# A change to a kernel

A Trainium2 kernel in raw Bass. Each change is traced through the code before it is run; then its result is given, and at the end why.

## The inputs

The reference program's inputs, by name, type and shape:

~~~text
L0_attn_hidden_states: float32 [1, 2048, 128]
L0_attn_Wq: float32 [128, 128]
L0_attn_Wk: float32 [128, 128]
L0_attn_Wv: float32 [128, 128]
L0_attn_Wg: float32 [128, 128]
L0_attn_Wo: float32 [128, 128]
L0_attn_lepe_w: float32 [128, 1, 5]
L0_attn_lepe_b: float32 [128]
L0_ffn_Wqkv: float32 [6, 128, 3072]
L0_ffn_q_scale: float32 [6, 64]
L0_ffn_k_scale: float32 [6, 64]
L0_ffn_Wo: float32 [6, 1024, 128]
L0_ffn_ln_g: float32 [6, 128]
L0_ffn_ln_b: float32 [6, 128]
L0_ffn_W1: float32 [6, 128, 682]
L0_ffn_b1: float32 [6, 682]
L0_ffn_W2: float32 [6, 341, 128]
L0_ffn_b2: float32 [6, 128]
~~~

## The kernel

This version passes the check below. Parts that the changes do not touch are left out, as marked.

~~~python
from contextlib import ExitStack
import concourse.bass as bass
import numpy as np
from concourse import mybir
F32 = mybir.dt.float32
F32R = mybir.dt.float32r
BF16 = mybir.dt.bfloat16
ALU = mybir.AluOpType
ACT = mybir.ActivationFunctionType
AX = mybir.AxisListType
P = 128
S = 2048
D = 128
T = 256
G = S // T
C = T // P
NCH = S // P
T1 = 512
G1 = S // T1
C1 = T1 // P
W = 32
NW = P // W
DEPTH = 6
N = DEPTH * G
H = 16
DH = 64
HALF = DH // 2
HQ = 4
HP = H // 2
INNER = H * DH
F = 341
FT = [(0, 128), (128, 128), (256, 85)]
KEYS = 2 * W
H1, DK = 8, 16
KLEPE = 5
NEG = -1e25
TINY = 1e-24
LN_EPS = 1e-5
QK_SCALE = 8.0
LG, LB, B1A, B1G, B2 = 0, 1, 2, 5, 8
VB, KB, QB = 0, 1, 2
HIGH = ("whv_done", "whk_done", "whq_done")
LOW = ("wlv_done", "wlk_done", "wlq_done")
PTB, WO, NORM, FF = 4, 5, 6, 7
SCHEDULE = """a_vs0 a_v0 a_vs1 b_lnq a_sqy0 a_sqx0 b_rcq a_v1 a_mx0 a_rot0 a_x0 a_my0 b_sub0 b_rq w_h1 b_scale0 a_sqy1
    b_max0 c_xs b_exp0 a_mx1 a_rot1 a_y0 c_xb b_nrm0 c_zsq a_sqx1 a_halo a_xs+1 a_my1 c_rs b_sum0 b_s0 b_scale1
    a_lnk b_rqt b_s1 a_sqy2 a_x1 b_pto0 b_sub1 c_zh a_rh a_y1 c_wo c_zl b_s2 c_mu b_s3 c_var a_norm0 a_x2 b_pto1
    a_rl a_rck a_y2 b_pt0 b_exp1 a_rot2 a_sqx2 b_max1 b_oto0 c_zn a_mx2 a_my2 b_sum1 c_gelu0 b_pt1 b_att0 b_nrm1
    b_att1 c_h0 w_l0 a_sp0 a_rot3 a_kn0 w_h0 a_xh+1 a_sp1 b_wo a_kn1 a_xl+1 a_x3 a_sqy3 b_pto2 a_y3 b_pt2 c_hm0
    c_h1 a_mx3 a_my3 w_l1 b_att2 c_hm1 c_gelu1 b_xb a_sqx3 b_pt3 c_h2 b_pto3 c_hm2 a_norm1 c_gelu2 b_att3 c_wh
    c_wl w_h2 c_fin c_down w_l2 b_oto1""".split()
LAG = {"w": 0, "a": 0, "b": 1, "c": 2}
def part(token):
    name, plus = (token[:-2], 1) if token.endswith("+1") else (token, 0)
    return name.rstrip("0123456789"), int(name[-1]) if name[-1].isdigit() else 0, LAG[token[0]] - plus
def run(parts, tail):
    for it in range(-1, N + 2):
        for name, i, lag in map(part, SCHEDULE):
            if name in parts and 0 <= it - lag < N:
                parts[name](it - lag, i)
        if it >= N:
            for g in range(G - 2) if it == N else (G - 2, G - 1):
                tail(g)
# ... lines 64 to 75 left out
    both = lambda a: np.concatenate([a, a], 1)
# ... lines 77 to 85 left out
    mask = np.where(np.stack([first, seen, np.roll(first, W, 0)], 1), 0.0, NEG)
    ind = np.zeros((P, W), f32)
    sel = np.zeros((P, HQ, P), f32)
# ... lines 89 to 102 left out
def program(nc, a):
    with ExitStack() as ctx:
        def sb(name, shape, dt=F32):
            return ctx.enter_context(nc.sbuf_tensor(name, shape, dt))
        def sem(name):
            return ctx.enter_context(nc.semaphore(name))
        ps = ctx.enter_context(nc.psum_tensor("ps", [P, 8, 512], F32))
        XA = sb("XA", [P, 1 + S])
        XB = sb("XB", [P, 1 + 2 * T])
        rope = sb("rope", [P, 2, 4, T])
        wh = sb("wh", [P, 3 * INNER], F32R)
        wl = sb("wl", [P, 3 * INNER], F32R)
        wo = sb("wo", [P, HP, D])
        w1h = sb("w1h", [P, 2 * F], F32R)
        w1l = sb("w1l", [P, 2 * F], F32R)
        w2 = sb("w2", [P, 3, D])
        veca = sb("veca", [P, 2, 4])
        vecc = sb("vecc", [P, 2, 9])
        Kt = sb("Kt", [P, 2, HQ, T])
        Kb = sb("Kb", [P, HP, T])
        Kh = sb("Kh", [P, HP, W])
        Qtb = sb("Qtb", [P, 2, 2, HQ, T])
        UV = sb("UV", [P, 2, 4, 2 * T])
        sq = sb("sq", [P, 2, 2, 2 * T])
        xs = sb("xs", [P, T])
        xh = sb("xh", [P, 2, T], F32R)
        xl = sb("xl", [P, 2, T], F32R)
        raw = sb("raw", [P, 3 * INNER])
        w1raw = sb("w1raw", [P, 2 * F])
        Vs = sb("Vs", [P, 2, C, 512])
        V2 = sb("V2", [P, 2, 4 * C, 512])
        E = sb("E", [P, C, HP, 2, KEYS])
        PT = sb("PT", [P, HP, P])
        OT = sb("OT", [P, C, HP, P])
        R = sb("R", [P, 2, T])
        Rh = sb("Rh", [P, T], F32R)
        Rl = sb("Rl", [P, T], F32R)
        rq = sb("rq", [P, C, HQ, HQ])
        mx = sb("mx", [P, C, H])
        rs = sb("rs", [P, C, H])
        ri = sb("ri", [P, C, H])
        zs = sb("zs", [P, T])
        zr = sb("zr", [P, T])
        zh = sb("zh", [P, T], F32R)
        zl = sb("zl", [P, T], F32R)
        hid = sb("hid", [P, 3, T])
        mask = sb("mask", [P, 3, KEYS], BF16)
        identb = sb("identb", [P, P], BF16)
        ident = sb("ident", [P, P])
        ind = sb("ind", [P, W])
        sel = sb("sel", [P, HQ, P], F32R)
        mean = sb("mean", [P, P])
        cen = sb("cen", [P, P])
        ln256 = sb("ln256", [P, 1])
        eps = sb("eps", [P, 1])
        zq = hid[:, 0, :]
        hf = D // 2
        V2flat = V2[:, :, :, :].rearrange("p a w n -> p (a w n)")
        xt = V2flat[:, 0:S].rearrange("p (c n) -> p c n", c=NCH)
        xn = V2flat[:, S:2 * S].rearrange("p (c n) -> p c n", c=NCH)
        vT = V2flat[:, 2 * S:3 * S + KLEPE - 1]
        xr = raw[:, 0:S].rearrange("p (c n) -> p c n", c=NCH)
        Qt = Qtb[:, 0, :, :, :]
        Qb = Qtb[:, 1, :, :, :].rearrange("p h j t -> p (h j) t")
        Qflat = Qtb[:, :, :, :, :].rearrange("p a h j t -> p (a h j t)")
        qT = Qflat[:, 0:S]
        wb = Qflat[:, S:S + 5 * P]
        kvs = Qflat[:, S + 5 * P:S + 6 * P]
        ksb = Qflat[:, S + 6 * P:S + 7 * P]
        blk = Qflat[:, S + 7 * P:S + 8 * P]
        lw = Qflat[:, S + 8 * P:S + 8 * P + KLEPE + 1]
        ksum = Qflat[:, S + 8 * P + 8:S + 8 * P + 9]
        vsum = Qflat[:, S + 8 * P + 9:S + 8 * P + 10]
        rope1 = rope[:, 0, :, :].rearrange("p i t -> p (i t)")[:, 0:NCH * 2 * DK].rearrange("p (c a n) -> p c a n", c=NCH, a=2)
        stats = E[:, 0, 0:4, :, :].rearrange("p j r n -> p (j r n)")[:, 0:6 * NCH].rearrange("p (c n) -> p c n", c=NCH)
        mv = E[:, 0, 4:8, :, :].rearrange("p j r n -> p (j r n)")[:, 0:2 * NCH].rearrange("p (c n) -> p c n", c=NCH)
        rstd1 = OT[:, 0, 0, 0:NCH]
        sqf = sq[:, :, :, :].rearrange("p a b n -> p (a b) n")
        Kst = Kt[:, :, :, :].rearrange("p h q t -> p (h q) t")
        SEMS = """const_in x_in b1_in scratch_out out_done
            bn_done mv_done rs1_done xn_done xT_done qkv1_done u1_done qk1_done v1_done kv_done kvs_done
            qT_done vTp_done vT_done f1_done cv_done o1_done y1_done x1_done memset_done pool_set sel_done
            tab_in w_in w1_in veca_in wo_in w2_in vecc_in whv_done whk_done whq_done wlv_done wlk_done wlq_done w1h_done w1l_done xa_done xs_done xh_done xl_done
            vproj_done vs_done v2_in v2_halo k_in q_in proj_done sq_done mul_done rot_done norm_done rc_done ln_done r_done
            rh_done rl_done rkb_done khat_done k_halo rqt_done rq_done s_done e_done m_done sub_done p_done rs_done
            ri_done pt_done pts_done pn_done o_done ots_done wo_done xb_done cb_done z_act mu_done
            zsq_done var_done zln_done rstd_done zn_done zb_done zh_done zl_done h_done gelu_done hm_done w2_done
            fin_done fin_sum""".split()
        s = {name: sem(name) for name in SEMS}
        block = ctx.enter_context(nc.Block())
        @block.sync
        def _(e):
# ... lines 195 to 203 left out
            def weights_a(l):
                if l:
                    for low in LOW:
                        e.wait_ge(s[low], l)
                    e.wait_ge(s["mul_done"], (l - 1) * G * 16)
                e.dma_start(raw[:, :], a["Wqkv"][l]).then_inc(s["w_in"], 16)
                e.dma_start(veca[:, l % 2, :], a["veca"][l]).then_inc(s["veca_in"], 16)
            def weights_b(l):
                if l:
                    e.wait_ge(s["wo_done"], l * G * C)
                e.dma_start(wo[:, :, :], a["Wo2"][l]).then_inc(s["wo_in"], 16)
            def weights_c(l):
                if l:
                    e.wait_ge(s["w1l_done"], l)
                    e.wait_ge(s["xa_done"], l * G)
                e.dma_start(w1raw[:, :], a["W1"][l]).then_inc(s["w1_in"], 16)
                e.dma_start(vecc[:, l % 2, :], a["vecc"][l]).then_inc(s["vecc_in"], 16)
            def weights_d(l):
                if l:
                    e.wait_ge(s["w2_done"], l * G)
                e.dma_start(w2[:, :, :], a["W2"][l]).then_inc(s["w2_in"], 16)
            def tables(m):
                if m:
                    e.wait_ge(s["tab_in"], m * 16)
                if m >= 2:
                    e.wait_ge(s["mul_done"], (m - 1) * 16)
                e.dma_start(rope[:, m % 2, :, :], a["c_rope"][m % G]).then_inc(s["tab_in"], 16)
            def windows(m):
# ... lines 232 to 236 left out
                for r in range(2):
# ... lines 238 to 240 left out
                    for w in range(NW - 1):
                        e.dma_start(V2[r * DH:r * DH + W, m % 2, C * w + C:C * w + 2 * C, :],
                                    Vs[w * W:(w + 1) * W, r, :, :]).then_inc(s["v2_in"], 16)
                    e.dma_start(V2[r * DH:r * DH + W, m % 2, 1, :], Vs[P - W:P, r, 0, :]).then_inc(s["v2_in"], 16)
            def halo(m):
                e.wait_ge(s["v2_in"], (m + 1) * 256)
                if m:
                    e.wait_ge(s["o_done"], (m - 1) * C + 1)
                for r in range(2):
                    e.dma_start(V2[r * DH:r * DH + W, 1 - m % 2, 0, :],
                                V2[r * DH + W:(r + 1) * DH, m % 2, 4 * C - 1, :]).then_inc(s["v2_halo"], 16)
            def keys(m):
                e.wait_ge(s["khat_done"], m * 2 + 2)
                e.wait_ge(s["k_halo"], m + 1)
                if m:
                    e.wait_ge(s["s_done"], m * C)
                for hq in range(HQ):
                    for half in range(2):
                        p0, j0 = hq // 2 * DH + half * W, hq % 2 * HQ
                        e.dma_start(Kb[p0:p0 + W, j0:j0 + HQ, :],
                                    Kt[hq * W:(hq + 1) * W, half, :, :]).then_inc(s["k_in"], 16)
            def queries(m):
                e.wait_ge(s["rot_done"], m * 8 + 8)
                if m:
                    e.wait_ge(s["s_done"], m * C)
                for hq in range(HQ):
                    for half in range(2):
                        p0, j0 = hq // 2 * DH + half * W, hq % 2 * HQ
                        e.dma_start(Qb[p0:p0 + W, j0:j0 + HQ, :],
                                    Qt[hq * W:(hq + 1) * W, half, :, :]).then_inc(s["q_in"], 16)
# ... lines 271 to 303 left out
        def _(e):
            def mm(out, lhsT, rhs, start=True, stop=True, **kw):
                return e.matmul(out, lhsT, rhs, start=start, stop=stop, **kw)
            def mm3(out, hi, lo, mh, ml, start=True, stop=True):
                mm(out, hi, mh, start, False)
                mm(out, lo, mh, False, False)
                return mm(out, hi, ml, False, stop)
            e.wait_ge(s["const_in"], 64)
            e.wait_ge(s["memset_done"], 6)
            for g in range(G1):
                for c in range(C1):
                    e.wait_ge(s["xn_done"], g * C1 + c + 1)
                    ins = e.transpose(ps[:, g, c * P:(c + 1) * P], xn[:, g * C1 + c, :], ident[:, :])
                ins.then_inc(s["xT_done"], 1)
            e.wait_ge(s["b1_in"], 16 * 8)
            def kv_sums(c):
                e.wait_ge(s["qk1_done"], c + 1)
                e.wait_ge(s["v1_done"], c + 1)
                b = c % 2
                k_t = UV[:, b, 1, P:2 * P]
                v_t = sqf[:, b, 0:P]
                mm(ps[:, 2, 0:P + 1], k_t, sqf[:, b, 0:P + 1], c == 0, c == NCH - 1)
                mm(ps[:, 3, 0:1], v_t, sqf[:, b, P:P + 1], c == 0, c == NCH - 1)
                if c >= 4 and c % 2 == 0:
                    e.wait_ge(s["qT_done"], c // 2 - 1)
                e.transpose(ps[:, 4 + (c // 2) % 2, (c % 2) * P:(c % 2 + 1) * P], UV[:, b, 1, 0:P],
                            ident[:, :]).then_inc(s["kv_done"], 1)
            e.wait_ge(s["xa_done"], G)
            for c in range(NCH):
# ... lines 333 to 335 left out
                mm(ps[:, c % 2, 0:2 * P], XA[:, 1 + c * P:1 + (c + 1) * P], wb[:, 0:2 * P])
                mm(ps[:, 6 + c % 2, 0:P], XA[:, 1 + c * P:1 + (c + 1) * P], wb[:, 2 * P:3 * P]).then_inc(s["qkv1_done"], 1)
                if c >= 1:
                    kv_sums(c - 1)
# ... lines 340 to 342 left out
            for g in range(G1):
                if g >= 2:
                    e.wait_ge(s["vT_done"], g - 1)
                mm(ps[:, g % 2, :], wb[:, 2 * P:3 * P], XA[:, 1 + g * T1:1 + (g + 1) * T1]).then_inc(s["vTp_done"], 1)
            e.wait_ge(s["kvs_done"], 4)
            e.wait_ge(s["qT_done"], NCH // 2)
            for g in range(G1):
                if g >= 1:
                    e.wait_ge(s["o1_done"], g)
                mm(ps[:, 4, :], wb[:, 3 * P:4 * P], XA[:, 1 + g * T1:1 + (g + 1) * T1])
                mm(ps[:, 5, :], kvs, qT[:, g * T1:(g + 1) * T1])
                mm(ps[:, 6, :], ksb, qT[:, g * T1:(g + 1) * T1]).then_inc(s["f1_done"], 1)
                e.wait_ge(s["o1_done"], g + 1)
                if g >= 1:
                    e.wait_ge(s["x1_done"], g)
                for c in range(C1):
                    ins = mm(ps[:, 7, c * P:(c + 1) * P], sqf[:, 3, c * P:(c + 1) * P], wb[:, 4 * P:5 * P])
                ins.then_inc(s["y1_done"], 1)
            e.wait_ge(s["x1_done"], G1)
            e.wait_ge(s["sel_done"], 4)
            def a_v(m, c):
                xs = slice(c * P, (c + 1) * P)
                if c == 0:
                    e.wait_ge(s["xl_done"], m + 1)
                if c == 0 and m % G == 0:
                    e.wait_ge(s["wlv_done"], m // G + 1)
                for r in range(2):
                    if c == 1:
                        e.wait_ge(s["vs_done"], m * 4 + r + 1)
                    elif m and r == 0:
                        e.wait_ge(s["sq_done"], m * 8)
                    elif m:
                        e.wait_ge(s["mul_done"], m * 16)
                    cols = slice(VB * INNER + r * 512, VB * INNER + (r + 1) * 512)
                    mm3(ps[:, r, :], xh[:, m % 2, xs], xl[:, m % 2, xs], wh[:, cols], wl[:, cols]).then_inc(s["vproj_done"], 1)
            def project(m, p, half):
                for i in range(2):
                    c0 = (KB if p < 2 else QB) * INNER + half * 512 + (2 * (p % 2) + i) * P
                    ins = mm3(ps[:, half, i * T:(i + 1) * T], wh[:, c0:c0 + P], wl[:, c0:c0 + P], xh[:, m % 2, :],
                              xl[:, m % 2, :])
                ins.then_inc(s["proj_done"], 1)
            def a_x(m, p):
                if p % 2 == 0 and m % G == 0:
                    e.wait_ge(s[LOW[KB + p // 2]], m // G + 1)
                if p == 0:
                    e.wait_ge(s["vs_done"], m * 4 + 3)
                elif p == 3:
                    e.wait_ge(s["khat_done"], m * 2 + 1)
                else:
                    e.wait_ge(s["sq_done"], m * 8 + 2 * p)
                project(m, p, 0)
            def a_y(m, p):
                if p == 0:
                    e.wait_ge(s["vs_done"], m * 4 + 4)
                elif p == 3:
                    e.wait_ge(s["khat_done"], m * 2 + 2)
                else:
                    e.wait_ge(s["mul_done"], m * 16 + 4 * p)
                project(m, p, 1)
            def a_norm(m, side):
                e.wait_ge(s["sq_done"], m * 8 + 4 * side + 4)
                if side:
                    e.wait_ge(s["rc_done"], m * 2 + 1)
                elif m:
                    e.wait_ge(s["rq_done"], m)
                for half in range(2):
                    for q in range(HQ):
                        ins = mm(ps[q * W:(q + 1) * W, NORM, side * T:(side + 1) * T], ind[:, :],
                                 sq[:, q // 2, half, q % 2 * T:(q % 2 + 1) * T], half == 0, half == 1,
                                 tile_position=(0, q * W))
                ins.then_inc(s["norm_done"], 1)
            def a_sp(m, b):
                e.wait_ge(s["rl_done"], m + 1)
                if b == 0:
                    e.wait_ge(s["sq_done"], m * 8 + 6)
                else:
                    e.wait_ge(s["mul_done"], m * 16 + 12)
                for i in range(2):
                    out = ps[:, b, i * T:(i + 1) * T]
                    mm(out, sel[:, 2 * b + i, :], Rh[:, :], True, False)
                    ins = mm(out, sel[:, 2 * b + i, :], Rl[:, :], False, True)
                ins.then_inc(s["rkb_done"], 1)
            def b_rqt(n, _):
                e.wait_ge(s["r_done"], n * 2 + 2)
                for c in range(C):
                    ins = e.transpose(ps[:, NORM, T + c * P:T + (c + 1) * P], R[:, 1, c * P:(c + 1) * P], ident[:, :])
                ins.then_inc(s["rqt_done"], 1)
            def b_s(n, i):
                c, heads = i // 2, range(i % 2 * HQ, i % 2 * HQ + HQ)
                chosen = 0 if n % G == 0 and c == 0 else 1
                if i % 2 == 0:
                    if i == 2:
                        e.wait_ge(s["e_done"], n * C + c)
                    elif n:
                        e.wait_ge(s["ots_done"], n * 4)
                    for r in range(2):
                        if i == 0 and r == 1:
                            e.wait_ge(s["k_in"], n * 128 + 128)
                        for w in range(NW):
                            g = (w + r) % NW
                            rows, v = slice(g * W, (g + 1) * W), chosen if chosen else 2 * r
                            mm(ps[w * W:(w + 1) * W, 2 + r, :].rearrange("p (j k) -> p j k", j=HP), identb[rows, rows],
                               mask[rows, v:v + 1, :].broadcast_to([W, HP, KEYS]), True, False, skip_group_check=True,
                               tile_position=(g * W, w * W))
                if i == 0:
                    e.wait_ge(s["q_in"], n * 128 + 128)
                for h in heads:
                    for r in range(2):
                        for w in range(NW):
                            c0 = c * P + w * W
                            rows = slice(r * DH, (r + 1) * DH)
                            spans = [(Kb[rows, h, c0 - W:c0 + W], 0, KEYS)] if c0 else [
                                (Kh[rows, h, :], 0, W), (Kb[rows, h, 0:W], W, KEYS)]
                            for k, k0, k1 in spans:
                                ins = mm(ps[w * W:(w + 1) * W, 2 + r, h * KEYS + k0:h * KEYS + k1], Qb[rows, h, c0:c0 + W],
                                         k, False, True, skip_group_check=True, tile_position=(r * DH, w * W))
                if i % 2:
                    ins.then_inc(s["s_done"], 1)
            def b_pt(n, i):
                c = i // 2
                if i % 2 == 0:
                    e.wait_ge(s["pn_done"], n * C + c + 1)
                if n or i:
                    e.wait_ge(s["pts_done"], n * 4 + i)
                for h in range(HQ):
                    if i == 1 and h == HQ - 1:
                        e.wait_ge(s["v2_in"], n * 256 + 256)
                    ins = e.transpose(ps[:, PTB, h * P:(h + 1) * P], E[:, c, i % 2 * HQ + h, :, :], ident[:, :])
                ins.then_inc(s["pt_done"], 1)
            def b_att(n, i):
                c, heads = i // 2, range(i % 2 * HQ, i % 2 * HQ + HQ)
                if i == 0:
                    e.wait_ge(s["e_done"], n * C + C)
                elif i == 2:
                    e.wait_ge(s["ots_done"], n * 4 + 2)
                if i % 2 == 0:
                    mm(ps[:, 2, 0:1], identb[:, :], identb[:, 0:1])
                e.wait_ge(s["pts_done"], n * 4 + i + 1)
                for h in heads[::2]:
                    for w in range(NW):
                        for r, h in ((0, h), (1, h + 1), (0, h + 1), (1, h)):
                            rows = slice(r * DH, (r + 1) * DH)
                            ins = mm(ps[h % 2 * DH:(h % 2 + 1) * DH, 2 + r, h // 2 * P + w * W:h // 2 * P + (w + 1) * W],
                                     V2[rows, n % 2, C * w + c, h * DH:(h + 1) * DH], PT[rows, h, w * W:(w + 1) * W],
                                     tile_position=(r * DH, h % 2 * DH))
                if i % 2:
                    ins.then_inc(s["o_done"], 1)
            def out_proj(n, c):
                if c == 0 and n % G == 0:
                    e.wait_ge(s["wo_in"], n // G * 16 + 16)
                if c:
                    e.wait_ge(s["xb_done"], n * C + 1)
                elif n:
                    e.wait_ge(s["zn_done"], n)
                e.wait_ge(s["ots_done"], n * 4 + 2 * c + 2)
                for h in range(HP):
                    ins = mm(ps[:, WO, 0:P], wo[:, h, :], OT[:, c, h, :], h == 0, h == HP - 1)
                ins.then_inc(s["wo_done"], 1)
            def b_wo(n, _):
                out_proj(n, 0)
            def c_wo(j, _):
                out_proj(j, 1)
            def c_mu(j, _):
                e.wait_ge(s["z_act"], j * 2 + 2)
                mm(ps[:, WO, 0:T], cen[:, :], zs[:, :]).then_inc(s["mu_done"], 1)
            def c_var(j, _):
                e.wait_ge(s["zsq_done"], j + 1)
                mm(ps[:, WO, T:2 * T], mean[:, :], zq[:, :]).then_inc(s["var_done"], 1)
            def c_h(j, i):
                f0, width = FT[i]
# ... lines 513 to 519 left out
                for r, c0 in ((0, F + f0), (1, f0)):
                    ins = mm3(ps[0:width, FF, r * T:(r + 1) * T], w1h[:, c0:c0 + width], w1l[:, c0:c0 + width], zh[:, :],
                              zl[:, :])
                ins.then_inc(s["h_done"], 1)
            def c_down(j, _):
                e.wait_ge(s["hm_done"], j * 3 + 3)
                if j % G == 0:
                    e.wait_ge(s["w2_in"], j // G * 16 + 16)
                for i, (_, width) in enumerate(FT):
                    ins = mm(ps[:, FF, 0:T], w2[0:width, i, :], hid[0:width, i, :], i == 0, i == 2)
                ins.then_inc(s["w2_done"], 1)
            def tail(g):
                e.wait_ge(s["xa_done"], DEPTH * G + g + 1)
                if g >= 2:
                    e.wait_ge(s["fin_sum"], g - 1)
                else:
                    e.wait_ge(s["sq_done"], N * 8)
                    e.wait_ge(s["mul_done"], N * 16)
                for c in range(C):
                    ins = e.transpose(ps[:, g % 2, c * P:(c + 1) * P], XA[:, 1 + g * T + c * P:1 + g * T + (c + 1) * P],
                                      ident[:, :])
                ins.then_inc(s["fin_done"], 1)
            run({"a_v": a_v, "a_x": a_x, "a_y": a_y, "a_norm": a_norm, "a_sp": a_sp, "b_rqt": b_rqt, "b_s": b_s, "b_pt": b_pt,
                 "b_att": b_att, "b_wo": b_wo, "c_wo": c_wo, "c_mu": c_mu, "c_var": c_var, "c_h": c_h,
                 "c_down": c_down}, tail)
        @block.vector
        def _(e):
# ... lines 547 to 556 left out
                e.wait_ge(s["bn_done"], c + 1)
                e.bn_aggr(mv[:, c, :], stats[:, c, :]).then_inc(s["mv_done"], 1)
            e.wait_ge(s["mv_done"], NCH)
            e.tensor_scalar(rstd1, mv[:, :, 1], LN_EPS, None, ALU.add).then_inc(s["mv_done"], 1)
            e.wait_ge(s["rs1_done"], 2)
            for c in range(NCH):
                e.tensor_scalar(xn[:, c, :], xt[:, c, :], mv[:, c, 0:1], rstd1[:, c:c + 1], ALU.subtract,
                                ALU.mult).then_inc(s["xn_done"], 1)
            e.wait_ge(s["const_in"], 64)
            e.tensor_copy(sel[:, :, :], Kst[:, 0:HQ, 0:P]).then_inc(s["sel_done"], 1)
            e.tensor_copy(mask[:, :, :], Kst[:, 0:3, P:P + KEYS]).then_inc(s["sel_done"], 1)
            e.tensor_copy(identb[:, :], ident[:, :]).then_inc(s["sel_done"], 1)
            e.tensor_scalar(cen[:, :], ident[:, :], -1.0 / D, None, ALU.add).then_inc(s["sel_done"], 1)
            for g in range(G1):
                e.wait_ge(s["xT_done"], g + 1)
                e.tensor_copy(XA[:, 1 + g * T1:1 + (g + 1) * T1], ps[:, g, :]).then_inc(s["xa_done"], 2)
            e.wait_ge(s["b1_in"], 16 * 8)
            hd = DK // 2
            for c in range(NCH):
                e.wait_ge(s["qkv1_done"], c + 1)
                if c >= 2:
                    e.wait_ge(s["qk1_done"], c - 1)
                src = ps[:, c % 2, 0:2 * P].rearrange("p (h d) -> p h d", d=DK)
                u = UV[:, c % 2, 0, 0:2 * P].rearrange("p (h d) -> p h d", d=DK)
                v = UV[:, c % 2, 0, 2 * P:4 * P].rearrange("p (h d) -> p h d", d=DK)
# ... lines 582 to 623 left out
            def multiply(m, p, half):
                side, l = p // 2, m // G
                for i in range(2):
                    slot, table = ((0, 0), (1, 1), (2, 1), (3, 0))[2 * half + i]
                    t0 = (2 if side == 0 else 0) + table
                    e.scalar_tensor_tensor(UV[:, p % 2, slot, :].rearrange("p (i t) -> p i t", i=2),
                                           ps[:, half, :].rearrange("p (i t) -> p i t", i=2),
                                           veca[:, l % 2, 2 * side + half:2 * side + half + 1],
                                           rope[:, m % 2, t0:t0 + 1, :].broadcast_to([P, 2, T]), ALU.mult,
                                           ALU.mult).then_inc(s["mul_done"], 1)
            def a_mx(m, p):
                if p == 0:
                    e.wait_ge(s["tab_in"], m * 16 + 16)
                if p == 0 and m % G == 0:
                    e.wait_ge(s["veca_in"], m // G * 16 + 16)
                if m or p >= 2:
                    e.wait_ge(s["rot_done"], m * 8 + 2 * p - 2)
                e.wait_ge(s["proj_done"], m * 8 + 2 * p + 1)
                multiply(m, p, 0)
            def a_my(m, p):
                e.wait_ge(s["sq_done"], m * 8 + 2 * p + 1)
                multiply(m, p, 1)
            def clamp(step, side):
                e.wait_ge(s["norm_done"], step * 2 + side + 1)
                if step and side == 0:
                    e.wait_ge(s["rl_done"], step)
                elif step:
                    e.wait_ge(s["rqt_done"], step)
                e.tensor_scalar(R[:, side, :], ps[:, NORM, side * T:(side + 1) * T], TINY, None,
                                ALU.max).then_inc(s["rc_done"], 1)
            def a_rck(m, _):
                clamp(m, 0)
            def b_rcq(n, _):
                clamp(n, 1)
            def a_kn(m, b):
                e.wait_ge(s["rkb_done"], m * 2 + b + 1)
                e.wait_ge(s["rot_done"], m * 8 + 2 * b + 2)
                k = Kt[:, :, 2 * b:2 * b + 2, :]
                r = ps[:, b:b + 1, :].rearrange("p o (i t) -> p o i t", i=2)
                e.tensor_tensor(k, r.broadcast_to([P, 2, 2, T]), k, ALU.mult).then_inc(s["khat_done"], 1)
            def b_rq(n, _):
                e.wait_ge(s["rqt_done"], n + 1)
                rqt = ps[:, NORM, T:T + C * P].rearrange("p (c q r) -> p c r q", c=C, q=HQ)
                e.tensor_scalar(rq[:, :, :, :], rqt[:, :, 0:HQ, :], QK_SCALE, None, ALU.mult).then_inc(s["rq_done"], 1)
            def heads(x):
                return x.rearrange("p j r k -> p (j r) k")
            def b_scale(n, c):
                e.wait_ge(s["s_done"], n * C + c + 1)
                e.wait_ge(s["rq_done"], n + 1)
                if n:
                    e.wait_ge(s["pt_done"], (n - 1) * 4 + 2 * c + 2)
                by_row = rq[:, c].rearrange("p h q -> p (h q)").rearrange("p (r j) -> p r j", r=2)
                e.tensor_tensor(E[:, c].rearrange("p j r k -> p r j k"),
                                ps[:, 2:4, :].rearrange("p r (j k) -> p r j k", k=KEYS),
                                by_row.unsqueeze(3).broadcast_to([P, 2, HP, KEYS]), ALU.mult).then_inc(s["e_done"], 1)
            def b_max(n, c):
                e.wait_ge(s["e_done"], n * C + c + 1)
                e.tensor_reduce(mx[:, c], heads(E[:, c]), AX.X, ALU.max).then_inc(s["m_done"], 1)
            def b_sum(n, c):
                e.wait_ge(s["p_done"], n * C + c + 1)
                e.tensor_reduce(rs[:, c], heads(E[:, c]), AX.X, ALU.add).then_inc(s["rs_done"], 1)
                e.wait_ge(s["rs_done"], n * C + c + 1)
                e.reciprocal(ri[:, c], rs[:, c]).then_inc(s["ri_done"], 1)
            def residual(n, c):
                e.wait_ge(s["wo_done"], n * C + c + 1)
                x0 = 1 + n % 2 * T + c * P
                e.tensor_tensor(XB[:, x0:x0 + P], ps[:, WO, 0:P], XA[:, n % G * T + c * P + 1:n % G * T + (c + 1) * P + 1],
                                ALU.add).then_inc(s["xb_done"], 1)
                if c == 0 and n % G == 0:
                    e.memset(XB[:, 0:1], 0.0).then_inc(s["cb_done"], 1)
                elif c == 0 and n % 2 == 0:
                    e.wait_ge(s["xb_done"], n * C)
                    e.tensor_copy(XB[:, 0:1], XB[:, 2 * T:2 * T + 1]).then_inc(s["cb_done"], 1)
            def b_xb(n, _):
                residual(n, 0)
            def c_xb(j, _):
                residual(j, 1)
            def c_zn(j, _):
                e.wait_ge(s["rstd_done"], j + 1)
                if j % G == 0:
                    e.wait_ge(s["vecc_in"], j // G * 16 + 16)
                e.scalar_tensor_tensor(zs[:, :], ps[:, WO, 0:T], vecc[:, j // G % 2, LG:LG + 1], zr[:, :], ALU.mult,
                                       ALU.mult).then_inc(s["zn_done"], 1)
            def c_hm(j, i):
                width = FT[i][1]
                e.wait_ge(s["gelu_done"], j * 3 + i + 1)
                e.scalar_tensor_tensor(hid[0:width, i, :], ps[0:width, FF, T:2 * T],
                                       vecc[0:width, j // G % 2, B1A + i:B1A + i + 1], hid[0:width, i, :], ALU.add,
                                       ALU.mult).then_inc(s["hm_done"], 1)
            def c_fin(j, _):
                e.wait_ge(s["w2_done"], j + 1)
                e.wait_ge(s["xs_done"], min(j + 2, N) * 2)
                x0 = 1 + j % 2 * T
                e.scalar_tensor_tensor(XA[:, j % G * T + 1:j % G * T + T + 1], ps[:, FF, 0:T],
                                       vecc[:, j // G % 2, B2:B2 + 1], XB[:, x0:x0 + T], ALU.add,
                                       ALU.add).then_inc(s["xa_done"], 1)
            def tail(g):
                e.wait_ge(s["scratch_out"], 32)
                e.wait_ge(s["fin_done"], g + 1)
                xg = xr[:, g * C:(g + 1) * C, :]
                e.tensor_tensor(xg, ps[:, g % 2, 0:T].rearrange("p (c n) -> p c n", c=C), xg, ALU.add).then_inc(s["fin_sum"], 1)
# ... lines 725 to 728 left out
        def _(e):
            def act(out, in_, f=ACT.Copy, **kw):
                return e.activation(out, in_, f, **kw)
            def logarithm_and_exponential():
                e.preload_act_table_set("natural_log_exp_and_others")
# ... lines 734 to 740 left out
            def high_parts(i):
                o = slice(i * INNER, (i + 1) * INNER)
                act(wh[:, o], raw[:, o]).then_inc(s[HIGH[i]], 1)
# ... lines 744 to 746 left out
            def q_transposed(pr):
                e.wait_ge(s["kv_done"], 2 * pr + 2)
                act(qT[:, pr * 2 * P:(pr + 1) * 2 * P], ps[:, 4 + pr % 2, 0:2 * P]).then_inc(s["qT_done"], 1)
# ... lines 750 to 762 left out
            def w_h(k, i):
                l = k // G + 1
                if k % G == G - 1 and l < DEPTH:
                    e.wait_ge(s["w_in"], l * 16 + 16)
                    if i == VB:
                        e.wait_ge(s["vproj_done"], k * 4 + 4)
                    else:
                        e.wait_ge(s["proj_done"], k * 8 + 4 * i)
                    high_parts(i)
            def c_wh(j, _):
                l = j // G + 1
                if j % G == G - 1 and l < DEPTH:
                    e.wait_ge(s["w1_in"], l * 16 + 16)
                    e.wait_ge(s["h_done"], j * 3 + 3)
                    act(w1h[:, :], w1raw[:, :]).then_inc(s["w1h_done"], 1)
            def a_xs(m, _):
                x0 = m % G * T
                e.wait_ge(s["xa_done"], m + 1)
                if m:
                    e.wait_ge(s["xl_done"], m)
                act(xs[0:hf, :], XA[0:hf, x0 + 1:x0 + 1 + T]).then_inc(s["xs_done"], 1)
                act(xs[hf:, :], XA[hf:, x0:x0 + T]).then_inc(s["xs_done"], 1)
            def a_xh(m, _):
                e.wait_ge(s["xs_done"], m * 2 + 2)
                if m >= 2:
                    e.wait_ge(s["proj_done"], (m - 1) * 8)
                act(xh[:, m % 2, :], xs[:, :]).then_inc(s["xh_done"], 1)
            def a_halo(m, _):
                if m % G:
                    e.wait_ge(s["k_in"], m * 128)
                    e.wait_ge(s["s_done"], (m - 1) * C + 1)
                    act(Kh[:, :, :], Kb[:, :, T - W:]).then_inc(s["k_halo"], 1)
            def a_vs(m, c):
                if c == 0 and m:
                    e.wait_ge(s["v2_in"], m * 256)
                for r in range(2):
                    e.wait_ge(s["vproj_done"], m * 4 + 2 * c + r + 1)
                    act(Vs[:, r, c, :], ps[:, r, :]).then_inc(s["vs_done"], 1)
            def a_sqy(m, p):
                e.wait_ge(s["proj_done"], m * 8 + 2 * p + 2)
                if m or p >= 2:
                    e.wait_ge(s["norm_done"], m * 2 + p // 2)
                act(sq[:, p % 2, 1, :], ps[:, 1, :], ACT.Square).then_inc(s["sq_done"], 1)
            def a_sqx(m, p):
                e.wait_ge(s["mul_done"], m * 16 + 4 * p + 2)
                act(sq[:, p % 2, 0, :], ps[:, 0, :], ACT.Square).then_inc(s["sq_done"], 1)
            def inverse_root(step, side):
                e.wait_ge(s["rc_done"], step * 2 + side + 1)
                act(R[:, side, :], R[:, side, :], ACT.Ln, scale=2.0 ** 16).then_inc(s["ln_done"], 1)
                e.wait_ge(s["ln_done"], step * 2 + side + 1)
                act(R[:, side, :], R[:, side, :], ACT.Exp, scale=-0.5, bias=ln256[:, 0:1]).then_inc(s["r_done"], 1)
            def a_lnk(m, _):
                inverse_root(m, 0)
            def b_lnq(n, _):
                inverse_root(n, 1)
            def a_rh(m, _):
                e.wait_ge(s["r_done"], m * 2 + 1)
                if m:
                    e.wait_ge(s["rkb_done"], m * 2)
                act(Rh[:, :], R[:, 0, :]).then_inc(s["rh_done"], 1)
            def b_exp(n, c):
                e.wait_ge(s["sub_done"], n * C + c + 1)
                act(E[:, c], E[:, c], ACT.Exp).then_inc(s["p_done"], 1)
            def b_pto(n, i):
                e.wait_ge(s["pt_done"], n * 4 + i + 1)
                if i % 2 == 0 and (i or n):
                    e.wait_ge(s["o_done"], n * C + i // 2)
                act(PT[:, i % 2 * HQ:i % 2 * HQ + HQ, :], ps[:, PTB, :]).then_inc(s["pts_done"], 1)
            def b_oto(n, c):
                for i in range(2):
                    if i == 0:
                        e.wait_ge(s["o_done"], n * C + c + 1)
                    if i == 0 and n:
                        e.wait_ge(s["wo_done"], (n - 1) * C + c + 1)
                    act(OT[:, c, 4 * i:4 * i + 4, :], ps[:, 2 + i, :]).then_inc(s["ots_done"], 1)
            def c_xs(j, _):
                x0 = j % 2 * T
                e.wait_ge(s["xb_done"], j * C + C)
                e.wait_ge(s["cb_done"], j // 2 + 1)
                if j:
                    e.wait_ge(s["zl_done"], j)
                act(zs[0:hf, :], XB[0:hf, x0 + 1:x0 + 1 + T]).then_inc(s["z_act"], 1)
                act(zs[hf:, :], XB[hf:, x0:x0 + T]).then_inc(s["z_act"], 1)
            def c_zsq(j, _):
                e.wait_ge(s["mu_done"], j + 1)
                act(zq[:, :], ps[:, WO, 0:T], ACT.Square).then_inc(s["zsq_done"], 1)
            def c_rs(j, _):
                e.wait_ge(s["var_done"], j + 1)
                act(zr[:, :], ps[:, WO, T:2 * T], ACT.Ln, bias=eps[:, 0:1]).then_inc(s["zln_done"], 1)
                e.wait_ge(s["zln_done"], j + 1)
                act(zr[:, :], zr[:, :], ACT.Exp, scale=-0.5).then_inc(s["rstd_done"], 1)
            def c_zh(j, _):
                e.wait_ge(s["zn_done"], j + 1)
                act(zs[:, :], zs[:, :], ACT.Identity, bias=vecc[:, j // G % 2, LB:LB + 1]).then_inc(s["zb_done"], 1)
                e.wait_ge(s["zb_done"], j + 1)
                act(zh[:, :], zs[:, :]).then_inc(s["zh_done"], 1)
            def c_gelu(j, i):
                width = FT[i][1]
                e.wait_ge(s["h_done"], j * 3 + i + 1)
                act(hid[0:width, i, :], ps[0:width, FF, 0:T], ACT.Gelu,
                    bias=vecc[0:width, j // G % 2, B1G + i:B1G + i + 1]).then_inc(s["gelu_done"], 1)
                if i == 2:
                    logarithm_and_exponential()
# ... lines 866 to 869 left out
        def _(e):
            e.memset(ln256[:, :], float(np.log(256.0))).then_inc(s["pool_set"], 1)
            e.memset(eps[:, :], LN_EPS).then_inc(s["pool_set"], 1)
            def low_parts(i):
                o = slice(i * INNER, (i + 1) * INNER)
                e.tensor_tensor(wl[:, o], raw[:, o], wh[:, o], ALU.subtract).then_inc(s[LOW[i]], 1)
# ... lines 876 to 880 left out
            def w_l(k, i):
                l = k // G + 1
                if k % G == G - 1 and l < DEPTH:
                    e.wait_ge(s[HIGH[i]], l + 1)
                    low_parts(i)
            def c_wl(j, _):
                l = j // G + 1
                if j % G == G - 1 and l < DEPTH:
                    e.wait_ge(s["w1h_done"], l + 1)
                    e.tensor_tensor(w1l[:, :], w1raw[:, :], w1h[:, :], ALU.subtract).then_inc(s["w1l_done"], 1)
            def a_xl(m, _):
                e.wait_ge(s["xh_done"], m + 1)
                e.tensor_tensor(xl[:, m % 2, :], xs[:, :], xh[:, m % 2, :], ALU.subtract).then_inc(s["xl_done"], 1)
            def a_halo(m, _):
                if m % G == 0:
                    if m:
                        e.wait_ge(s["s_done"], (m - 1) * C + 1)
                    e.memset(Kh[:, :, :], 0.0).then_inc(s["k_halo"], 1)
            def a_rot(m, p):
                if p == 0:
                    e.wait_ge(s["sel_done"], 4)
                if m and p % 2 == 0:
                    e.wait_ge(s["k_in" if p == 0 else "q_in"], m * 128)
                q = 2 * (p % 2)
                for half, (x, y, op, count) in enumerate(((0, 2, ALU.subtract, 3), (3, 1, ALU.add, 4))):
                    e.wait_ge(s["mul_done"], m * 16 + 4 * p + count)
                    dst = (Kt if p < 2 else Qt)[:, half, q:q + 2, :]
                    u, v = (UV[:, p % 2, i, :].rearrange("p (i t) -> p i t", i=2) for i in (x, y))
                    e.tensor_tensor(dst, u, v, op).then_inc(s["rot_done"], 1)
            def a_rl(m, _):
                e.wait_ge(s["rh_done"], m + 1)
                e.tensor_tensor(Rl[:, :], R[:, 0, :], Rh[:, :], ALU.subtract).then_inc(s["rl_done"], 1)
            def b_sub(n, c):
                e.wait_ge(s["m_done"], n * C + c + 1)
                ev = E[:, c].rearrange("p j r k -> p (j r) k")
                e.tensor_tensor(ev, ev, mx[:, c].unsqueeze(2).broadcast_to([P, H, KEYS]), ALU.subtract).then_inc(s["sub_done"], 1)
            def c_zl(j, _):
                e.wait_ge(s["zh_done"], j + 1)
                e.tensor_tensor(zl[:, :], zs[:, :], zh[:, :], ALU.subtract).then_inc(s["zl_done"], 1)
            def b_nrm(n, c):
                e.wait_ge(s["ri_done"], n * C + c + 1)
                ev = E[:, c].rearrange("p j r k -> p (j r) k")
                e.tensor_tensor(ev, ev, ri[:, c].unsqueeze(2).broadcast_to([P, H, KEYS]), ALU.mult).then_inc(s["pn_done"], 1)
            run({"b_nrm": b_nrm, "w_l": w_l, "c_wl": c_wl, "c_zl": c_zl, "a_xl": a_xl, "a_halo": a_halo, "a_rot": a_rot, "a_rl": a_rl, "b_sub": b_sub},
                lambda g: None)
def kernel(**inputs):
# ... lines 927 to 931 left out
    A = lambda k: inp["L0_attn_" + k]
    B = lambda k: inp["L0_ffn_" + k]
# ... lines 934 to 946 left out
    halves = lambda x: _np.tile(x.reshape(DEPTH, 1, 2, HALF), (1, HQ, 1, 1)).transpose(0, 1, 3, 2).reshape(DEPTH, P, 2)
# ... lines 948 to 957 left out
    aps = {k: nc.dram_tensor("in_" + k, v.shape, _mybir.dt.from_np(v.dtype), kind="ExternalInput").ap()
           for k, v in arrays.items()}
    aps["out"] = nc.dram_tensor("out_0", (S, D), _mybir.dt.float32, kind="ExternalOutput").ap()
    aps["scratch"] = nc.dram_tensor("scratch", (S, D), _mybir.dt.float32, kind="Internal").ap()
# ... lines 962 to 965 left out
~~~

## The check

Each version is built for the chip and then run in the instruction-level simulator with its race detector on. The run must end, and the outputs must be finite and agree with the reference within bounds. A version can fail by a data race, a semaphore race, a deadlock, NaN or inf, wrong values, a read of memory that it has not written, or a refusal by the build. The simulator fills memory that was never written with NaN and refuses most reads of bytes that still belong to an earlier tile.

## Change 1, to the kernel above

~~~diff
--- before.py
+++ after.py
@@ -42,13 +42,13 @@
 HIGH = ("whv_done", "whk_done", "whq_done")
 LOW = ("wlv_done", "wlk_done", "wlq_done")
 PTB, WO, NORM, FF = 4, 5, 6, 7
-SCHEDULE = """a_vs0 a_v0 a_vs1 b_lnq a_sqy0 a_sqx0 b_rcq a_v1 a_mx0 a_rot0 a_x0 a_my0 b_sub0 b_rq w_h1 b_scale0 a_sqy1
-    b_max0 c_xs b_exp0 a_mx1 a_rot1 a_y0 c_xb b_nrm0 c_zsq a_sqx1 a_halo a_xs+1 a_my1 c_rs b_sum0 b_s0 b_scale1
-    a_lnk b_rqt b_s1 a_sqy2 a_x1 b_pto0 b_sub1 c_zh a_rh a_y1 c_wo c_zl b_s2 c_mu b_s3 c_var a_norm0 a_x2 b_pto1
-    a_rl a_rck a_y2 b_pt0 b_exp1 a_rot2 a_sqx2 b_max1 b_oto0 c_zn a_mx2 a_my2 b_sum1 c_gelu0 b_pt1 b_att0 b_nrm1
-    b_att1 c_h0 w_l0 a_sp0 a_rot3 a_kn0 w_h0 a_xh+1 a_sp1 b_wo a_kn1 a_xl+1 a_x3 a_sqy3 b_pto2 a_y3 b_pt2 c_hm0
-    c_h1 a_mx3 a_my3 w_l1 b_att2 c_hm1 c_gelu1 b_xb a_sqx3 b_pt3 c_h2 b_pto3 c_hm2 a_norm1 c_gelu2 b_att3 c_wh
-    c_wl w_h2 c_fin c_down w_l2 b_oto1""".split()
+SCHEDULE = """a_vs0 a_v0 a_vs1 b_lnq a_sqy0 a_sqx0 b_rcq a_v1 a_mx0 a_rot0 a_x0 a_my0 b_sub0 b_rq w_h1 b_scale0 a_sqy1 b_max0
+    c_xs b_exp0 a_mx1 a_rot1 a_y0 c_xb b_nrm0 c_zsq a_sqx1 a_halo a_xs+1 a_my1 c_rs b_sum0 b_s0 b_scale1 a_lnk b_rqt
+    b_s1 a_sqy2 a_x1 b_pto0 b_sub1 c_zh a_rh a_y1 c_wo c_zl b_s2 c_mu b_s3 c_var a_norm0 a_x2 b_pto1 a_rl a_rck a_y2
+    b_pt0 b_exp1 a_rot2 a_sqx2 b_max1 b_oto0 c_zn a_mx2 a_my2 b_sum1 c_gelu0 b_pt1 b_att0 b_nrm1 b_att1 c_h0 w_l0
+    a_sp0 a_rot3 w_h0 a_xh+1 b_wo a_sp1 a_kn0 a_kn1 a_xl+1 a_x3 a_sqy3 b_pto2 a_y3 b_pt2 c_hm0 c_h1 a_mx3 a_my3 w_l1
+    b_att2 c_hm1 c_gelu1 b_xb a_sqx3 b_pt3 c_h2 b_pto3 c_hm2 a_norm1 c_gelu2 b_att3 c_wh c_wl w_h2 c_fin c_down w_l2
+    b_oto1""".split()
 LAG = {"w": 0, "a": 0, "b": 1, "c": 2}
 def part(token):
     name, plus = (token[:-2], 1) if token.endswith("+1") else (token, 0)
@@ -118,9 +118,13 @@
         w2 = sb("w2", [P, 3, D])
         veca = sb("veca", [P, 2, 4])
         vecc = sb("vecc", [P, 2, 9])
-        Kt = sb("Kt", [P, 2, HQ, T])
-        Kb = sb("Kb", [P, HP, T])
-        Kh = sb("Kh", [P, HP, W])
+        KK = sb("KK", [P, HP * W + 2 * HP * T])
+        Kh = KK[:, 0:HP * W].rearrange("p (h k) -> p h k", h=HP)
+        Kb = KK[:, HP * W:HP * (W + T)].rearrange("p (h t) -> p h t", h=HP)
+        Kt = KK[:, HP * (W + T):HP * (W + 2 * T)].rearrange("p (x q t) -> p x q t", x=2, q=HQ)
+        def last_and_first(rows, h):
+            step = HP * W + h * (T - W)
+            return KK[rows, h * W:h * W + 2 * step].rearrange("p (a k) -> p a k", a=2)[:, :, 0:W]
         Qtb = sb("Qtb", [P, 2, 2, HQ, T])
         UV = sb("UV", [P, 2, 4, 2 * T])
         sq = sb("sq", [P, 2, 2, 2 * T])
@@ -148,6 +152,7 @@
         hid = sb("hid", [P, 3, T])
         mask = sb("mask", [P, 3, KEYS], BF16)
         identb = sb("identb", [P, P], BF16)
+        fourb = sb("fourb", [P, P], BF16)
         ident = sb("ident", [P, P])
         ind = sb("ind", [P, W])
         sel = sb("sel", [P, HQ, P], F32R)
@@ -178,7 +183,7 @@
         mv = E[:, 0, 4:8, :, :].rearrange("p j r n -> p (j r n)")[:, 0:2 * NCH].rearrange("p (c n) -> p c n", c=NCH)
         rstd1 = OT[:, 0, 0, 0:NCH]
         sqf = sq[:, :, :, :].rearrange("p a b n -> p (a b) n")
-        Kst = Kt[:, :, :, :].rearrange("p h q t -> p (h q) t")
+        Kst = KK[:, HP * (W + T):HP * (W + 2 * T)].rearrange("p (x t) -> p x t", x=HP)
         SEMS = """const_in x_in b1_in scratch_out out_done
             bn_done mv_done rs1_done xn_done xT_done qkv1_done u1_done qk1_done v1_done kv_done kvs_done
             qT_done vTp_done vT_done f1_done cv_done o1_done y1_done x1_done memset_done pool_set sel_done
@@ -359,7 +364,7 @@
                     ins = mm(ps[:, 7, c * P:(c + 1) * P], sqf[:, 3, c * P:(c + 1) * P], wb[:, 4 * P:5 * P])
                 ins.then_inc(s["y1_done"], 1)
             e.wait_ge(s["x1_done"], G1)
-            e.wait_ge(s["sel_done"], 4)
+            e.wait_ge(s["sel_done"], 6)
             def a_v(m, c):
                 xs = slice(c * P, (c + 1) * P)
                 if c == 0:
@@ -411,16 +416,21 @@
                                  sq[:, q // 2, half, q % 2 * T:(q % 2 + 1) * T], half == 0, half == 1,
                                  tile_position=(0, q * W))
                 ins.then_inc(s["norm_done"], 1)
-            def a_sp(m, b):
-                e.wait_ge(s["rl_done"], m + 1)
-                if b == 0:
-                    e.wait_ge(s["sq_done"], m * 8 + 6)
+            def a_sp(m, i):
+                if i:
+                    e.wait_ge(s["rkb_done"], m * 2 + 1)
                 else:
-                    e.wait_ge(s["mul_done"], m * 16 + 12)
-                for i in range(2):
-                    out = ps[:, b, i * T:(i + 1) * T]
-                    mm(out, sel[:, 2 * b + i, :], Rh[:, :], True, False)
-                    ins = mm(out, sel[:, 2 * b + i, :], Rl[:, :], False, True)
+                    e.wait_ge(s["rl_done"], m + 1)
+                for x in range(2):
+                    for b in range(2):
+                        if x == 0 and i == 0 and b == 0:
+                            e.wait_ge(s["sq_done"], m * 8 + 6)
+                        elif x == 0 and i == 0:
+                            e.wait_ge(s["mul_done"], m * 16 + 12)
+                        q = 2 * b + i
+                        rows = slice(q * W, (q + 1) * W)
+                        ins = mm(ps[:, b, i * T:(i + 1) * T], sel[rows, q, :], (Rh, Rl)[x][rows, :], x == 0, x == 1,
+                                 tile_position=(q * W, 0))
                 ins.then_inc(s["rkb_done"], 1)
             def b_rqt(n, _):
                 e.wait_ge(s["r_done"], n * 2 + 2)
@@ -438,11 +448,17 @@
                     for r in range(2):
                         if i == 0 and r == 1:
                             e.wait_ge(s["k_in"], n * 128 + 128)
+                        if chosen:
+                            rows = slice(r * DH, r * DH + W)
+                            mm(ps[:, 2 + r, :].rearrange("p (j k) -> p j k", j=HP), fourb[rows, :],
+                               mask[rows, 1:2, :].broadcast_to([W, HP, KEYS]), True, False, skip_group_check=True,
+                               tile_position=(r * DH, 0))
+                            continue
                         for w in range(NW):
                             g = (w + r) % NW
-                            rows, v = slice(g * W, (g + 1) * W), chosen if chosen else 2 * r
+                            rows = slice(g * W, (g + 1) * W)
                             mm(ps[w * W:(w + 1) * W, 2 + r, :].rearrange("p (j k) -> p j k", j=HP), identb[rows, rows],
-                               mask[rows, v:v + 1, :].broadcast_to([W, HP, KEYS]), True, False, skip_group_check=True,
+                               mask[rows, 2 * r:2 * r + 1, :].broadcast_to([W, HP, KEYS]), True, False, skip_group_check=True,
                                tile_position=(g * W, w * W))
                 if i == 0:
                     e.wait_ge(s["q_in"], n * 128 + 128)
@@ -451,11 +467,10 @@
                         for w in range(NW):
                             c0 = c * P + w * W
                             rows = slice(r * DH, (r + 1) * DH)
-                            spans = [(Kb[rows, h, c0 - W:c0 + W], 0, KEYS)] if c0 else [
-                                (Kh[rows, h, :], 0, W), (Kb[rows, h, 0:W], W, KEYS)]
-                            for k, k0, k1 in spans:
-                                ins = mm(ps[w * W:(w + 1) * W, 2 + r, h * KEYS + k0:h * KEYS + k1], Qb[rows, h, c0:c0 + W],
-                                         k, False, True, skip_group_check=True, tile_position=(r * DH, w * W))
+                            k = Kb[rows, h, c0 - W:c0 + W].rearrange("p (a k) -> p a k", a=2) if c0 else last_and_first(rows, h)
+                            ins = mm(ps[w * W:(w + 1) * W, 2 + r, h * KEYS:(h + 1) * KEYS].rearrange("p (a k) -> p a k", a=2),
+                                     Qb[rows, h, c0:c0 + W], k, False, True, skip_group_check=True,
+                                     tile_position=(r * DH, w * W))
                 if i % 2:
                     ins.then_inc(s["s_done"], 1)
             def b_pt(n, i):
@@ -465,18 +480,16 @@
                 if n or i:
                     e.wait_ge(s["pts_done"], n * 4 + i)
                 for h in range(HQ):
+                    if i == 0 and h == 1:
+                        e.wait_ge(s["e_done"], n * C + C)
                     if i == 1 and h == HQ - 1:
                         e.wait_ge(s["v2_in"], n * 256 + 256)
+                    if i == 2 and h == 1:
+                        e.wait_ge(s["ots_done"], n * 4 + 2)
                     ins = e.transpose(ps[:, PTB, h * P:(h + 1) * P], E[:, c, i % 2 * HQ + h, :, :], ident[:, :])
                 ins.then_inc(s["pt_done"], 1)
             def b_att(n, i):
                 c, heads = i // 2, range(i % 2 * HQ, i % 2 * HQ + HQ)
-                if i == 0:
-                    e.wait_ge(s["e_done"], n * C + C)
-                elif i == 2:
-                    e.wait_ge(s["ots_done"], n * 4 + 2)
-                if i % 2 == 0:
-                    mm(ps[:, 2, 0:1], identb[:, :], identb[:, 0:1])
                 e.wait_ge(s["pts_done"], n * 4 + i + 1)
                 for h in heads[::2]:
                     for w in range(NW):
@@ -566,6 +579,10 @@
             e.tensor_copy(sel[:, :, :], Kst[:, 0:HQ, 0:P]).then_inc(s["sel_done"], 1)
             e.tensor_copy(mask[:, :, :], Kst[:, 0:3, P:P + KEYS]).then_inc(s["sel_done"], 1)
             e.tensor_copy(identb[:, :], ident[:, :]).then_inc(s["sel_done"], 1)
+            for r in range(2):
+                rows = slice(r * DH, r * DH + W)
+                e.tensor_copy(fourb[rows, :].rearrange("p (g k) -> p g k", g=NW),
+                              ident[rows, rows].unsqueeze(1).broadcast_to([W, NW, W])).then_inc(s["sel_done"], 1)
             e.tensor_scalar(cen[:, :], ident[:, :], -1.0 / D, None, ALU.add).then_inc(s["sel_done"], 1)
             for g in range(G1):
                 e.wait_ge(s["xT_done"], g + 1)
@@ -656,7 +673,7 @@
             def b_rcq(n, _):
                 clamp(n, 1)
             def a_kn(m, b):
-                e.wait_ge(s["rkb_done"], m * 2 + b + 1)
+                e.wait_ge(s["rkb_done"], m * 2 + 2)
                 e.wait_ge(s["rot_done"], m * 8 + 2 * b + 2)
                 k = Kt[:, :, 2 * b:2 * b + 2, :]
                 r = ps[:, b:b + 1, :].rearrange("p o (i t) -> p o i t", i=2)
@@ -898,7 +915,7 @@
                     e.memset(Kh[:, :, :], 0.0).then_inc(s["k_halo"], 1)
             def a_rot(m, p):
                 if p == 0:
-                    e.wait_ge(s["sel_done"], 4)
+                    e.wait_ge(s["sel_done"], 6)
                 if m and p % 2 == 0:
                     e.wait_ge(s["k_in" if p == 0 else "q_in"], m * 128)
                 q = 2 * (p % 2)
~~~

### Trace

1. The hunks in order.
- SCHEDULE: `a_sp1` moves behind `b_wo`, and `a_kn0` moves behind `a_sp1`. Everything else only reflows.
- Tensors: Kt, Kb and Kh become views of KK, and `last_and_first` is added. fourb (BF16) is new. Kst becomes a KK view.
- PE waits for `sel_done` 6. `a_sp` is split by i (PSUM banks 0, 1; `rkb_done`).
- `b_s`: one mask matmul per r when `chosen`, and one key matmul per window (banks 2, 3).
- `b_pt` takes over the waits on `e_done` and `ots_done`. `b_att` loses them and a one-column matmul.
- Vector: two fourb copies. `a_kn` waits for both `rkb_done` counts. Pool waits for `sel_done` 6.

2. KK layout. Kh is columns 0..255, Kb is 256..2303 and Kt is 2304..4351; KK has 256 + 4096 = 4352 columns. The views meet without overlap. In `last_and_first`, h=0 gives step 256, strips 0..31 and 256..287, which are Kh[0] and Kb[0,0:32]. h=3 gives step 928, strips 96..127 and 1024..1055; Kb[3] starts at 256+768=1024. h=7 gives step 1824, strips 224..255 and 2048..2079; the slice ends at 224+3648=3872, inside KK. Kst has 8 rows of 256 over Kt, as before.

3. Space. KK equals the three old tensors. In bytes per partition:
- XA to w2: 8196+2052+8192+24576+4096+5456+1536=54104
- veca and vecc: 104
- KK, Qtb, UV, sq: 58368
- xs, xh, xl: 5120
- raw and w1raw: 15016
- Vs, V2, E, PT, OT: 61440
- R, Rh, Rl: 4096
- rq, mx, rs, ri: 512
- z tensors: 4096
- hid: 3072
- mask, identb, ident, ind, sel, mean, cen, scalars: 4360

The sum is 210288, and fourb adds 256 for 210544. The Trainium skill's SBUF page gives about 208 KiB usable, 212992. About 2400 bytes remain, and padding a few odd-sized tensors to 32 bytes takes roughly 250. It fits.

4. `sel_done`. The increments are sel, mask, identb, fourb twice, cen: six. PE and Pool wait for 6. fourb rows 0..31 and 64..95 are written from `ident[rows, rows]`, after `const_in` 64. PE reads only `fourb[rows, :]` for the same two row ranges, so no unwritten row is read. The broadcast source [32,4,32] matches the rearranged destination.

5. Is the single mask matmul equal to the old four? Before, window w took `mask[g rows, 1]` with g=(w+r)%4. With r=1 it took the next window's rows, and yet v was 1 for both r, while `first` needed `np.roll(first, W, 0)` as entry 2. A passing kernel with that choice needs `seen` to repeat every 32 rows. So rows 0..31 for r=0 and 64..95 for r=1, repeated four times by fourb, give the same values. When `chosen` is 0 the old `2 * r` branch remains (n%8==0, c=0). The definition of `seen` is left out.

6. Accumulation bits in banks 2, 3. The mask matmul has start=True over 128 partitions and 512 columns. By the Trainium skill's PSUM page this clears the bank in all four quadrants and sets all columns; the key matmuls with start=False then add. Two masks go to two banks, so neither clears the other. For bank 2 the mask sits on array rows 0..31 and the keys on 0..63; for bank 3 they sit on 64..95 and 64..127. They share array rows, so they are not disjoint row tiles racing into one bank. Columns and K fit: lhsT [32,128], moving [32,8,64].

7. Key matmuls. Output [32,2,32] is contiguous over 64 columns; moving for c0=32 is `Kb[rows, h, 0:64]` split in two, and for c0=0 Kh then Kb. The previous two spans had the same order. Ordering of Kh: `keys` waits for `k_halo` m+1 before raising `k_in`, and `b_s` waits for `k_in` n*128+128. The next halo write waits for `s_done` (m-1)*C+1, which comes after all c=0 reads. This closes.

8. `a_sp` values. NORM rows q*32..q*32+31 hold the sums for projection tile q (`ps[q * W:(q + 1) * W, NORM, ...]`). The output at bank b, half i is tile 2b+i, so a correct `sel[:, q, :]` can weigh only rows of block q; K=32 on those rows gives the same sum. sel's fill is left out.

9. `a_sp` banks. Call 0: q=0 to bank 0 columns 0..255 (start), q=2 to bank 1 (start), then the Rl pair adds. Only one group per bank is open. Call 1: q=1 on array rows 32..63 into bank 0, q=3 into bank 1. Could this row tile meet q=0's writes in bank 0? The skill's PSUM page warns of exactly that collision. `e.wait_ge(s["rkb_done"], m * 2 + 1)` waits for the last matmul of call 0, and the tensor page says matmuls complete in program order, so q=0 is done as well. The start in call 1 clears bits of finished columns, not data.

10. `a_sp` against readers. Bank 0 waits for `sq_done` 8m+6; `a_sqx2` itself waited for `mul_done` 16m+10, so the multiply's bank-0 read is over. Bank 1 waits for `mul_done` 16m+12. The second call inherits both. `a_kn` now waits for 2m+2, needed because call 1 finishes both banks; its Kt input waits for `rot_done` 8m+2b+2. `a_x3` and `a_y3` still wait for `khat_done`. Rh is rewritten after `rkb_done` 2m.

11. Does the new order deadlock? PE: `a_sp0`, `b_wo`, `a_sp1`. `b_wo` needs `ots_done` 4n+2 from `b_oto0`, which needs `b_att1`, earlier on PE; `zn_done` n comes from `c_zn`, on Vector before `a_kn0`. None waits for `a_sp1`. Vector has no item between the old and new places of `a_kn0`. No cycle.

12. Moved waits. `b_pt0` now waits for `e_done` 2n+2, set by `b_scale1`, needing `s_done` 2n+2 from `b_s3`, earlier on PE, and `pt_done` 4n of the last step. ACT sits in `b_pto0` waiting for `b_pt0`, but before that it passed `a_lnk` and `a_sqy2`, whose PE sources `a_norm0` and `a_y2` precede `b_pt0`. No Vector item up to `b_scale1` needs `b_pt0`. `b_pt2` waits for `ots_done` 4n+2, which `b_wo` has already passed.

13. The removed matmul. It wrote bank 2 column 0, later overwritten. `b_att0` writes banks 2, 3 after the `e_done` wait in `b_pt0`; `b_att2` writes after the `ots_done` wait in `b_pt2`. Both waits sit earlier on the same PE stream, so Vector's and ACT's reads are over. Row tile r writes only bank 2+r, and every `b_att` matmul has start=True, so no bits are inherited.

14. Forecast. No fault is found. The riskiest new access is `a_sp` call 1 into bank 0 from another row tile, closed by the `rkb_done` m*2+1 wait; next is `b_att0` without its own `e_done` wait, closed by `b_pt0`. What remains is the builder's view of F32R row tiles at 32-row positions, where the skill's row tiling with K=32 allows the positions. A pass is expected.

Verdict before the run: it passes the check (chance of passing: 86 in 100).

### Result

The version passed the check.

## Why change 1 passed

A near version failed with a data race:

~~~text
PsumBankConflict: PSUM bank conflict (core 0): PE WRITE(ps) and the earlier PE WRITE(ps) both use PSUM bank 0, partitions 0-31, and nothing orders them: the earlier instruction is PE instruction #187 and engine PE is only synchronized with PE instructions through #184. PSUM collision: two Tensor Engine matmuls from different row tiles (stationary operands at SBUF partitions 0 and 32, tiling mode 32x128) write the same PSUM bank quadrant (partitions 0-127 and 0-127) without ordering. The PE array runs different row tiles of one tiling mode concurrently; on trn2 this is NRT error 1004 (PSUM_COLLISION) at 4 or more fp32 columns per matmul and silently wrong sums at 1-2 columns.
[cut]
~~~

From that version to this one:

~~~diff
--- before.py
+++ after.py
@@ -418,5 +418,8 @@
                 ins.then_inc(s["norm_done"], 1)
             def a_sp(m, i):
-                e.wait_ge(s["rl_done"], m + 1)
+                if i:
+                    e.wait_ge(s["rkb_done"], m * 2 + 1)
+                else:
+                    e.wait_ge(s["rl_done"], m + 1)
                 for x in range(2):
                     for b in range(2):
~~~

The easiest place to break was `a_sp`. It used to multiply all 128 rows of `sel`; now each matmul takes only `rows = slice(q * W, (q + 1) * W)` at `tile_position=(q * W, 0)`. Bank 0 therefore gets q=0 from array rows 0–31 in the first call and q=1 from rows 32–63 in the second. Different columns do not help. The PSUM page says two TensorE writes from different row tiles into one bank and quadrant collide, and leaves the ordering to software.

The second call opens with `e.wait_ge(s["rkb_done"], m * 2 + 1)`. The first call's last matmul makes that increment. By the tensor page matmuls complete in program order, so q=0 and q=2 are done in banks 0 and 1.

The near version waited in both calls on `e.wait_ge(s["rl_done"], m + 1)`, which says nothing of the first call's writes in the same step. Its message names bank 0, stationary operands at partitions 0 and 32 in mode 32x128, with PE synchronized only through #184 while the earlier write is #187. Those are likely the q=0 and q=1 writes. In the starting kernel, full-row matmuls formed no separate row tiles.

The trace in hindsight. The forecast was right. Step 9 decided it: it asked whether the second row tile could meet q=0's writes in bank 0 and closed that with the `rkb_done` m*2+1 wait, the very line whose absence fails the near version. The recount gives 4352 columns for KK, 210544 bytes with fourb, and six `sel_done` increments. Step 5 inferred that `seen` repeats, and step 8 inferred the fill of `sel`; both rest on left-out lines, and the pass settles them for the tested inputs. The pass also settles step 14's doubt about F32R tiles at 32-row positions for the build and simulator; a chip run is not run.

To carry over. When full-row matmuls are split into row tiles, list for each PSUM bank and 32-partition quadrant which row tiles write it, even in separate columns or calls. Between two different ones of one tiling mode, look for a wait on a semaphore raised by the earlier matmuls or an explicit drain; a wait on the operands that does not itself follow from those matmuls does not order them.
